# A change to a kernel

A Trainium2 kernel in raw Bass. Each change is traced through the code before it is run; then its result is given, and at the end why.

## The inputs

From the reference program:

~~~python
kernel_name = 'mk_decoder_preln_d4_seqx_r8_5f64c3'
~~~

The reference program's inputs, by name, type and shape:

~~~text
x: float32 [4, 512, 128]
ctx_1024: float32 [4, 77, 128]
mask_BxS2_bk1: bool [4, 77]
L0_attn_W_qkv: float32 [128, 2048]
L0_attn_W_z: float32 [128, 1024]
L0_attn_W_b: float32 [128, 16]
L0_attn_W_a: float32 [128, 16]
L0_attn_dt_bias: float32 [16]
L0_attn_A_log: float32 [16]
L0_attn_conv_w: float32 [2048, 4]
L0_attn_norm_w: float32 [64]
L0_attn_W_out: float32 [1024, 128]
L0_xattn_Wq: float32 [128, 128]
L0_xattn_bq: float32 [128]
L0_xattn_Wk: float32 [128, 128]
L0_xattn_bk: float32 [128]
L0_xattn_Wv: float32 [128, 128]
L0_xattn_bv: float32 [128]
L0_xattn_Wo: float32 [128, 128]
L0_xattn_bo: float32 [128]
L0_ffn_gate_w: float32 [16, 128]
L0_ffn_gate_bias: float32 [16]
L0_ffn_w1: float32 [16, 64, 128]
L0_ffn_w2: float32 [16, 128, 64]
L0_ffn_w3: float32 [16, 64, 128]
L0_ffn_ws1: float32 [64, 128]
L0_ffn_ws2: float32 [128, 64]
L0_ffn_ws3: float32 [64, 128]
L1_attn_c_attn_w: float32 [384, 128]
L1_attn_c_attn_b: float32 [384]
L1_attn_q2l_w: float32 [32, 8]
L1_attn_q2l_b: float32 [32]
L1_attn_kv2l_w: float32 [32, 8]
L1_attn_kv2l_b: float32 [32]
L1_attn_l2o_w: float32 [8, 32]
L1_attn_l2o_b: float32 [8]
L1_attn_wqk_w: float32 [32, 32]
L1_attn_wqk_b: float32 [32]
L1_attn_cproj_w: float32 [128, 128]
L1_attn_cproj_b: float32 [128]
L1_xattn_Wq: float32 [128, 128]
L1_xattn_bq: float32 [128]
L1_xattn_Wk: float32 [128, 128]
L1_xattn_bk: float32 [128]
L1_xattn_Wv: float32 [128, 128]
L1_xattn_bv: float32 [128]
L1_xattn_Wo: float32 [128, 128]
L1_xattn_bo: float32 [128]
L1_ffn_router_DE: float32 [128, 8]
L1_ffn_w1_eDF: float32 [8, 128, 352]
L1_ffn_w3_eDF: float32 [8, 128, 352]
L1_ffn_w2_eFD: float32 [8, 352, 128]
L1_ffn_ws1_DF: float32 [128, 352]
L1_ffn_ws3_DF: float32 [128, 352]
L1_ffn_ws2_FD: float32 [352, 128]
L2_attn_Wk: float32 [128, 128]
L2_attn_Wq: float32 [128, 128]
L2_attn_Wv: float32 [128, 128]
L2_attn_Wo: float32 [128, 128]
L2_attn_bo: float32 [128]
L2_attn_kln_g: float32 [8]
L2_attn_kln_b: float32 [8]
L2_attn_qln_g: float32 [8]
L2_attn_qln_b: float32 [8]
L2_xattn_Wq: float32 [128, 1024]
L2_xattn_Wkv: float32 [128, 2048]
L2_xattn_Wo: float32 [1024, 128]
L2_xattn_bo: float32 [128]
L2_ffn_Wq: float32 [128, 512]
L2_ffn_Wk: float32 [128, 512]
L2_ffn_Wv: float32 [128, 512]
L2_ffn_Wqa: float32 [128, 64]
L2_ffn_Wqb: float32 [64, 512]
L2_ffn_Wka: float32 [128, 64]
L2_ffn_Wkb: float32 [64, 512]
L2_ffn_Wg1a: float32 [128, 16]
L2_ffn_Wg1b: float32 [16, 512]
L2_ffn_bg1: float32 [512]
L2_ffn_Wg2a: float32 [128, 16]
L2_ffn_Wg2b: float32 [16, 512]
L2_ffn_bg2: float32 [512]
L2_ffn_We: float32 [128, 4]
L2_ffn_Wga: float32 [128, 64]
L2_ffn_Wgb: float32 [64, 512]
L2_ffn_norm_w: float32 [64]
L2_ffn_Wo: float32 [512, 128]
L3_attn_W_in: float32 [512, 128]
L3_attn_conv_w: float32 [256, 1, 4]
L3_attn_conv_b: float32 [256]
L3_attn_W_ssm: float32 [258, 256]
L3_attn_A_log: float32 [2]
L3_attn_D_skip: float32 [2]
L3_attn_dt_bias: float32 [2]
L3_attn_W_out: float32 [128, 256]
L3_xattn_weight: float32 [128, 128]
L3_xattn_kp_w: float32 [128, 128]
L3_xattn_kp_b: float32 [128]
L3_ffn_ln_w: float32 [128]
L3_ffn_ln_b: float32 [128]
L3_ffn_router_w: float32 [128, 8]
L3_ffn_gate_w: float32 [8, 128, 256]
L3_ffn_up_w: float32 [8, 128, 256]
L3_ffn_down_w: float32 [8, 256, 128]
L3_ffn_sh_gate: float32 [128, 256]
L3_ffn_sh_up: float32 [128, 256]
L3_ffn_sh_down: float32 [256, 128]
~~~

## The kernel

This version passes the check below. Parts that the changes do not touch are left out, as marked.

~~~python
from contextlib import ExitStack
import numpy as np
import concourse.bass as bass
from concourse import mybir
F32 = mybir.dt.float32
I32 = mybir.dt.int32
BF16 = mybir.dt.bfloat16
U8 = mybir.dt.uint8
ALU = mybir.AluOpType
ACT = mybir.ActivationFunctionType
AX = mybir.AxisListType.X
P = 128
# ... lines 13 to 30 left out
        self.psum = ctx.enter_context(nc.psum_tensor("psum", [P, 8, 512], F32))
# ... lines 32 to 37 left out
    def sem(self, name):
        s = self.half.enter_context(self.nc.semaphore(name))
        self.half_sems.append(s.num)
        return s
# ... lines 42 to 55 left out
    def __init__(self, engine, sem, count=0):
        self.engine, self.sem, self.count = engine, sem, count
# ... lines 58 to 80 left out
        sem = m.pass_sem
# ... lines 82 to 156 left out
        per = P // inter
        tiles = [(None, E * inter, inter)] + [(g, g * P, P) for g in range(E // per)]
    else:
        cuts = [(c, min(P, inter - c)) for c in range(0, inter, P)]
        tiles = [(None, E * inter + c, r) for c, r in cuts]
# ... lines 162 to 168 left out
        sem = lambda n: m.sem(f"{name}_{n}")
# ... lines 170 to 288 left out
def route_grouped(m, lower16, lower4, bias):
    E, G = 16, 4
# ... lines 291 to 308 left out
def route_top1(m, lower):
    E = 8
# ... lines 311 to 319 left out
def cross_attention_stage(m, name, w):
    nc = m.nc
    cut = [(0, 6), (6, 12), (12, 16)]
    with ExitStack() as ctx:
        sb = lambda n, shape, dt=F32: ctx.enter_context(nc.sbuf_tensor(f"{name}_{n}", shape, dt))
        sem = lambda n: m.sem(f"{name}_{n}")
# ... lines 326 to 348 left out
        with nc.Block(no_gpsimd_drain=True) as block:
# ... lines 350 to 400 left out
            def _(dve):
# ... lines 402 to 419 left out
                for t in range(NT):
                    dve.wait_ge(scores_ready, t + 1)
                    base = 3 * (t % 2)
                    part = lambda n: m.psum[:, base + n, 0:(cut[n][1] - cut[n][0]) * S2].rearrange(
# ... lines 424 to 445 left out
def causal_attention(m, name, q_of, k_of, rows_of, v, bank_of, groups, scale, mixed):
# ... lines 447 to 449 left out
    with ExitStack() as ctx:
        sb = lambda n, shape, dt=F32: ctx.enter_context(nc.sbuf_tensor(f"{name}_{n}", shape, dt))
        sem = lambda n: m.sem(f"{name}_{n}")
# ... lines 453 to 469 left out
        with nc.Block(no_gpsimd_drain=True) as block:
# ... lines 471 to 539 left out
            def _(dve):
                chain = Chain(dve, chain_sem)
                for u in range(U + 1):
# ... lines 543 to 547 left out
                    if u >= NT and u % NT == 0 and u // NT <= H:
                        h = u // NT - 1
                        dve.wait_ge(exps_ready, NT * (h + 1))
                        part = total[:, NT * h:NT * (h + 1)]
# ... lines 552 to 561 left out
        sem = lambda n: m.sem(f"{name}_{n}")
# ... lines 563 to 676 left out
        sem = lambda n: m.sem(f"{name}_{n}")
# ... lines 678 to 749 left out
def stage_l2_xattn(m):
    nc, w, name = m.nc, m.weights("l2_xattn"), "l2_xattn"
    W, J = 64, 8
    limit = 5.0 * W ** 0.5
    with ExitStack() as ctx:
        sb = lambda n, shape, dt=F32: ctx.enter_context(nc.sbuf_tensor(f"{name}_{n}", shape, dt))
        sem = lambda n: m.sem(f"{name}_{n}")
# ... lines 757 to 774 left out
        with nc.Block(no_gpsimd_drain=True) as block:
# ... lines 776 to 819 left out
            def _(act):
# ... lines 821 to 826 left out
                for h in range(H):
# ... lines 828 to 832 left out
                    act.activation(prob[:, h % 3, :], clipped[:, h % 2, :], ACT.Exp,
                                   scale=W ** -0.5).then_inc(prob_ready, 1)
# ... lines 835 to 879 left out
def stage_l3_attn(m):
    nc, w, name = m.nc, m.weights("l3_attn"), "l3_attn"
    NH, NS = 2, 64
    with ExitStack() as ctx:
        sb = lambda n, shape, dt=F32: ctx.enter_context(nc.sbuf_tensor(f"{name}_{n}", shape, dt))
        sem = lambda n: m.sem(f"{name}_{n}")
# ... lines 886 to 910 left out
        a_ready = sem("a_ready")
        x_turned = sem("x_turned")
        xd_ready = sem("xd")
        sums_psum = sem("sums")
# ... lines 915 to 920 left out
        with nc.Block(no_gpsimd_drain=True) as block:
            @block.tensor
            def _(pe):
# ... lines 924 to 939 left out
                pe.wait_ge(a_ready, 1)
# ... lines 941 to 989 left out
            def _(dve):
# ... lines 991 to 996 left out
                dve.tensor_tensor(dt_raw[:, :, :], m.psum[:, 6, 0:NT * NH].rearrange("p (t h) -> p t h", h=NH),
                                  w["dt_bias"].unsqueeze(1).to_broadcast([P, NT, NH]), ALU.add).then_inc(dt_added, 1)
# ... lines 999 to 1007 left out
                ins.then_inc(a_ready, 1)
# ... lines 1009 to 1039 left out
        sem = lambda n: m.sem(f"{name}_{n}")
# ... lines 1041 to 1095 left out
def stage_l2_ffn(m):
    nc, w, name = m.nc, m.weights("l2_ffn"), "l2_ffn"
    NV, E, F, W, KD = 5, 4, 4, 64, 512
    HH = 2 * F
    with ExitStack() as ctx:
        sb = lambda n, shape, dt=F32: ctx.enter_context(nc.sbuf_tensor(f"{name}_{n}", shape, dt))
        sem = lambda n: m.sem(f"{name}_{n}")
# ... lines 1103 to 1108 left out
        msb = lambda n, shape, dt=F32: mid.enter_context(nc.sbuf_tensor(f"{name}_{n}", shape, dt))
        logit = msb("logit", [P, NT, E])
        cmp = msb("cmp", [P, 2, NT, E, E])
        top = msb("top", [P, NT])
# ... lines 1113 to 1138 left out
        with nc.Block(no_gpsimd_drain=True) as block:
# ... lines 1140 to 1155 left out
            def _(dve):
# ... lines 1157 to 1159 left out
                over = lambda a: a.unsqueeze(2).to_broadcast([P, NT, E])
                chain.link(dve.tensor_reduce(top[:, :], raw, AX, ALU.max))
                dve.tensor_tensor(logit[:, :, :], raw, over(top[:, :]), ALU.subtract).then_inc(pre_act, 1)
# ... lines 1163 to 1165 left out
                chain.link(dve.tensor_reduce(top[:, :], logit[:, :, :], AX, ALU.add))
                chain.link(dve.reciprocal(top[:, :], top[:, :]))
                chain.link(dve.tensor_tensor(share[:, :, :], own[:, :, :], logit[:, :, :], ALU.mult))
                dve.tensor_tensor(share[:, :, :], share[:, :, :], over(top[:, :]), ALU.mult).then_inc(shares_ready, 1)
# ... lines 1170 to 1179 left out
        sums_psum = sem("sums")
# ... lines 1181 to 1197 left out
        def read(n):
            t, j = divmod(n, NU)
            reads, s = (DVE_READS, by_dve) if j in DVE_READS else (ACT_READS, by_act)
            return s, t * len(reads) + reads.index(j) + 1
        head = lambda h: slice(W * (h % 2), W * (h % 2) + W)
        tok = lambda t: slice(t * P, (t + 1) * P)
        with nc.Block(no_gpsimd_drain=True) as block:
            @block.tensor
            def _(pe):
# ... lines 1207 to 1213 left out
                def by_features(weight, rhs):
                    def emit(bank):
                        for f in range(F):
                            ins = pe.matmul(bank[:, tok(f)], weight[:, tok(f)], rhs, start=True, stop=True)
                        return ins
                    return emit
                def k2_turn(bank):
                    for f in range(F):
                        ins = pe.transpose(bank[:, tok(f)], k2[:, tok(f)], m.ident)
                    return ins
                for t in range(NT):
                    x = m.xnT[:, tok(t)]
                    unit(t, 0, product(low_b[64:81, tok(t)], w["up_b"][64:81, :]))
                    unit(t, 1, product(low_b[96:113, tok(t)], w["up_b"][96:113, :]))
                    unit(t, 2, product(low_a[64:128, tok(t)], w["up_a"][64:128, :]))
# ... lines 1229 to 1232 left out
                    unit(t, 7, by_features(w["up_a"][0:64, :], low_a[0:64, tok(t)]))
# ... lines 1234 to 1237 left out
                    def sums(f):
# ... lines 1239 to 1243 left out
                        gd, ge = gk[:, 0, tok(f)], gk[:, 1, tok(f)]
# ... lines 1245 to 1261 left out
                    def output(f):
# ... lines 1263 to 1272 left out
                        for half in range(2):
                            h = 2 * f + half
                            ins = pe.matmul(m.psum[head(half), OUT, 0:P], v[:, W * h:W * h + W], att[:, h, :],
                                            start=t == 0, stop=True, skip_group_check=True)
# ... lines 1277 to 1289 left out
                    for f in range(F if t < NT - 1 else 0):
# ... lines 1291 to 1294 left out
                        elif f == 1:
# ... lines 1296 to 1299 left out
                        for n in range(NV):
                            dst = m.psum[:, first, tok(n)] if n < 4 else m.psum[:, first + 1, 0:P]
                            ins = pe.matmul(dst, k_out[:, n, tok(f)], v[:, tok(f)], start=True, stop=True)
                        ins.then_inc(kv_psum, 1)
            @block.gpsimd
            def _(pool):
                pool.memset(state[:, :, :, :], 0.0)
                for t in range(NT):
                    over = lambda a: a.unsqueeze(1).to_broadcast([P, E, P])
                    of = lambda a: a[:, t, :].unsqueeze(2).to_broadcast([P, E, P])
                    if t > 0:
                        pool.wait_ge(sums_psum, F * t)
                    pool.tensor_tensor(diag[:, :, :], over(m.ident), of(share), ALU.mult)
                    pool.tensor_tensor(mid_e[:, :, :], over(m.const["centred"]), of(own), ALU.mult)
                    pool.tensor_tensor(half_e[:, :, :], m.const["half_all"].unsqueeze(1).to_broadcast([P, E, 2]),
                                       own[:, t, :].unsqueeze(2).to_broadcast([P, E, 2]), ALU.mult)
                    pool.tensor_tensor(after_e[:, :, :], over(m.const["after"]), of(own),
                                       ALU.mult).then_inc(masks_ready, 1)
                    for f in range(F):
# ... lines 1319 to 1325 left out
                        pool.tensor_tensor(kg[:, s, 1:NV, :], kg[:, s, 1:NV, :], over(k2T[:, f, :]),
                                           ALU.mult).then_inc(k_ready, 1)
                    for f in range(F if 0 < t < NT - 1 else 0):
                        u = F * t + f
                        pool.wait_ge(mid_ready, u - F + 1)
                        pool.tensor_tensor(state[:, f, :, :], state[:, f, :, :],
                                           small[:, u, 1:2 * NV:2].unsqueeze(2).to_broadcast([P, NV, P]),
                                           ALU.mult).then_inc(scaled, 1)
            @block.scalar
            def _(act):
# ... lines 1336 to 1340 left out
                def copy_out(t, f):
                    act.wait_ge(o_psum, F * t + f + 1)
                    act.activation(outT[:, f, tok(t)], m.psum[:, OUT, 0:P], ACT.Copy).then_inc(o_read, 1)
                for t in range(NT):
# ... lines 1345 to 1358 left out
                    take(t, 5, flat(q1T[:, :, :]), scale=W ** -0.5)
                    take(t, 6, flat(k1T[:, :, :]))
                    take(t, 7, flat(q2T[:, :, :]), scale=W ** -0.5)
# ... lines 1362 to 1389 left out
            def _(dve):
                chain = Chain(dve, main_chain)
                for t in range(NT):
                    heads = lambda a: a.rearrange("p (h d) -> p h d", d=W)
                    over = lambda a: a.unsqueeze(2).to_broadcast([P, HH, W])
# ... lines 1395 to 1402 left out
                    for j in range(2):
                        dve.scalar_tensor_tensor(out=gk[:, j, :], in0=bank(j), scalar=0.0, in1=gk_log[:, j, :],
                                                 op0=ALU.min, op1=ALU.subtract).then_inc(by_dve, 1)
                    dve.wait_ge(unit_psum, NU * t + 3)
                    chain.link(dve.tensor_reduce(k2_top[:, :], heads(bank(2)), AX, ALU.max))
                    dve.tensor_tensor(heads(k2[:, :]), heads(bank(2)), over(k2_top[:, :]),
                                      ALU.subtract).then_inc(by_dve, 1)
# ... lines 1410 to 1412 left out
                    dve.tensor_tensor(heads(k2[:, :]), heads(k2[:, :]), over(k2_sum[:, :]), ALU.mult).then_inc(k2_ready, 1)
# ... lines 1414 to 1417 left out
                    def queries(f):
# ... lines 1419 to 1426 left out
                        dve.tensor_tensor(qg[:, s, 1:NV, :], qg[:, s, 1:NV, :],
                                          q2T[:, f, :].unsqueeze(1).to_broadcast([P, E, P]), ALU.mult).then_inc(q_ready, 1)
                        if t > 0:
                            dve.wait_ge(kv_read, F * t)
                            dve.tensor_tensor(state_mid[:, s, :, :], state[:, f, :, :],
                                              small[:, u, 0:2 * NV:2].unsqueeze(2).to_broadcast([P, NV, P]),
# ... lines 1433 to 1454 left out
                    for f in range(F if t < NT - 1 else 0):
# ... lines 1456 to 1460 left out
                        for half in range(2):
                            rows, cols = head(half), slice(W * half, W * half + W)
# ... lines 1463 to 1485 left out
        with nc.Block(no_gpsimd_drain=True) as block:
            @block.tensor
            def _(pe):
                for f in range(F):
                    pe.wait_ge(square_ready, f + 1)
                    pe.matmul(m.bank(f), m.const["blocks"], square[:, f % 2, :], start=True,
                              stop=True).then_inc(var_psum, 1)
                for f in range(F + 1):
                    if f < F:
                        if f >= 2:
                            pe.wait_ge(gate_ready, f - 1)
                        pe.matmul(m.bank(4 + f % 2), w["up_b"][0:64, tok(f)], low_b[0:64, :], start=True,
# ... lines 1498 to 1503 left out
            def _(act):
# ... lines 1505 to 1510 left out
                chain.link(act.activation(rms[:, :, :], m.psum[:, 0:F, :], ACT.Ln, scale=1.0 / W, bias=w["eps"]))
# ... lines 1512 to 1530 left out
def stage_l0_attn(m):
    nc, w, name = m.nc, m.weights("l0_attn"), "l0_attn"
    HV, W, F, L = 16, 64, 4, 6
# ... lines 1534 to 1537 left out
    with ExitStack() as ctx:
        sb = lambda n, shape, dt=F32: ctx.enter_context(nc.sbuf_tensor(f"{name}_{n}", shape, dt))
        sem = lambda n: m.sem(f"{name}_{n}")
        v = sb("v", [P, NT, HV * W])
        mid = ExitStack()
        msb = lambda n, shape, dt=F32: mid.enter_context(nc.sbuf_tensor(f"{name}_{n}", shape, dt))
# ... lines 1544 to 1587 left out
        tok = lambda t: slice(t * P, (t + 1) * P)
        with nc.Block(no_gpsimd_drain=True) as block:
            @block.tensor
            def _(pe):
                for t in range(NT):
                    ins = pe.matmul(m.psum[:, 6, 2 * HV * t:2 * HV * (t + 1)], m.xnT[:, tok(t)], w["ba"],
                                    start=True, stop=True)
                ins.then_inc(gates_psum, 1)
                def norms(i):
# ... lines 1597 to 1600 left out
                    for t in range(NT):
                        ins = pe.matmul(m.psum[:, 6, HV * t + 2 * c:HV * t + 2 * c + 2], sq[:, i % 2, tok(t)],
                                        m.const["halves_rows"], start=True, stop=True)
                    ins.then_inc(sq_psum, 1)
                def turn_v(i):
# ... lines 1606 to 1608 left out
                    for t in range(NT):
                        ins = pe.transpose(m.psum[:, 2 + i % 2, tok(t)], vT[:, i % 2, tok(t)], m.ident)
                    ins.then_inc(v_turned, 1)
                def spread(i):
                    if i == 0:
                        pe.wait_ge(rs_ready, 1)
                        for t in range(NT):
                            ins = pe.transpose(m.psum[0:HV, 6, tok(t)], rs[:, t, :], m.ident)
# ... lines 1617 to 1636 left out
                for f in range(F):
# ... lines 1638 to 1642 left out
                    for t in range(NT):
                        ins = pe.transpose(m.psum[:, 2 + f % 2, tok(t)], kT[:, f, tok(t)], m.ident)
# ... lines 1645 to 1651 left out
            def _(act):
# ... lines 1653 to 1682 left out
                for f in range(F):
                    act.wait_ge(k_turned, f + 1)
                    act.activation(k[:, :, tok(f)], by_tile(m.bank(2 + f % 2)), ACT.Copy).then_inc(k_copied, 1)
# ... lines 1686 to 1689 left out
                for p in range(2):
                    rows = slice(W * p, W * p + W)
# ... lines 1692 to 1705 left out
            def _(dve):
# ... lines 1707 to 1710 left out
                over = lambda a: a.unsqueeze(1).to_broadcast([P, NT, HV])
                dve.tensor_tensor(g_raw[:, :, :], products[:, :, HV:2 * HV], over(w["dt_bias"]),
# ... lines 1713 to 1718 left out
                for n in range(C):
                    if n == NEWTON:
# ... lines 1721 to 1725 left out
                        dve.tensor_scalar(rs[:, :, 0:2 * F], rs[:, :, 0:2 * F], W ** -0.5, None,
# ... lines 1727 to 1737 left out
                chain.link(dve.scalar_tensor_tensor(out=g[:, :, :], in0=g_raw[:, :, :], scalar=0.0,
                                                    in1=g_log[:, :, :], op0=ALU.max, op1=ALU.subtract))
                chain.link(dve.tensor_tensor(g[:, :, :], g[:, :, :], over(a_exp[:, :]), ALU.mult))
                dve.tensor_scalar(g[:, :, :], g[:, :, :], -1.0, None, ALU.mult).then_inc(g_ready, 1)
                dve.wait_ge(e_ready, 1)
                dve.wait_ge(g_ready, 1)
                dve.tensor_tensor(e_end[:, :, :], e_end[:, :, :], beta[:, :, :], ALU.mult)
        pre.close()
# ... lines 1746 to 1755 stand in the diff
        u_end = msb("u_end", [P, 2, 2, W])
        qs = msb("qs", [P, 2, 2, W])
        gu_ready = sem("gu")
# ... lines 1759 to 1765 stand in the diff
        ax_psum = sem("ax_psum")
        ax_ready = sem("ax")
        xx_psum = sem("xx_psum")
        xxT_psum = sem("xxT_psum")
        xl_ready = sem("xl")
        xlT_ready = sem("xlT")
# ... lines 1772 to 1781 left out
        def slots(n):
            fill = {1: [("ks", n - 1)], 2: [("u", n - 1)], 3: [("pu", n - 1)], 4: [("add", n - 1), ("prep", n + 1)],
                    5: [], L: [("turn", n + 1)]}
            for l in range(1, L + 1):
                yield l, [(kind, i) for kind, i in fill[l] if 0 <= i < PAIRS]
        def at(n, l, p):
# ... lines 1788 to 1795 stand in the diff
            @block.tensor
            def _(pe):
                def prep(n):
                    t, f = divmod(n, F)
                    for p in range(2):
                        rows = slice(W * p, W * p + W)
# ... lines 1802 to 1807 left out
                            pe.matmul(sums, m.const["after"], gu[:, p, i, :], start=True, stop=False)
                            pe.matmul(sums, m.later_bf[:, :], m.ident_bf[:, :], start=False, stop=True)
                        pe.matmul(bank[:, 0:P], kT[rows, f, tok(t)], kT[rows, f, tok(t)], start=True, stop=True)
                        pe.matmul(bank[:, P:2 * P], kT[rows, f, tok(t)], qT[rows, f, tok(t)], start=True,
                                  stop=True).then_inc(prep_psum, 1)
                def turn(n):
# ... lines 1814 to 1820 stand in the diff
                    for p in range(2 if t > 0 else 0):
                        rows = slice(W * p, W * p + W)
                        pe.wait_ge(state_ready, 2 * (n - F) + p + 1)
                        pe.wait_ge(o_ready, 2 * n + p - 1)
                        if n - 1 < PAIRS - F:
                            pe.wait_ge(state_ready, 2 * n + p - 1)
                        s = state[rows, f, :, :].rearrange("p i v -> p (i v)")
                        pe.matmul(m.psum[:, 6 + p, 0:P], kT[rows, f, tok(t)], s, start=True, stop=True)
                        pe.matmul(m.psum[:, 6 + p, P:2 * P], qT[rows, f, tok(t)], s, start=True,
                                  stop=True).then_inc(ks_psum, 1)
                def corrected(n):
                    t, f = divmod(n, F)
                    for p in range(2):
                        pe.wait_ge(xlT_ready, at(n, L, p))
                        if t > 0:
                            pe.wait_ge(r_ready, later(n) + p + 1)
                        elif n >= 1:
                            pe.wait_ge(o_ready, 2 * n + p - 1)
                        for i in range(2):
# ... lines 1840 to 1846 stand in the diff
                        pe.wait_ge(u_ready, 2 * n + p + 1)
                        for i in range(2):
                            ins = pe.matmul(m.psum[:, 6 + p, 384 + W * i:384 + W * i + W], ap[:, n % 2, p, PM, i, :],
                                            u_[:, p, i, :], start=True, stop=True)
                        ins.then_inc(pu_psum, 1)
                def add(n):
                    t, f = divmod(n, F)
                    for p in range(2 if t < NT - 1 else 0):
# ... lines 1855 to 1857 left out
                        pe.matmul(m.psum[W * p:W * p + W, 6 + p, 0:P], k[:, t, W * j:W * j + W],
# ... lines 1859 to 1863 left out
                for n in range(PAIRS + 1):
                    s = n % 2
                    for l, work in slots(n):
                        if n < PAIRS:
                            for p in range(2):
                                if l == 1:
# ... lines 1870 to 1881 stand in the diff
                        if n < PAIRS:
                            for p in range(2):
# ... lines 1884 to 1895 stand in the diff
                chain = Chain(act, act_chain)
                def prep(n):
                    t, f = divmod(n, F)
                    for p in range(2):
                        u = 2 * n + p
                        act.wait_ge(prep_psum, u + 1)
                        if n >= 1:
                            act.wait_ge(a_ready, u - 1)
# ... lines 1904 to 1921 left out
                prep(0)
                for n in range(PAIRS + 1):
                    for l, work in slots(n):
                        if n < PAIRS:
                            for p in range(2):
# ... lines 1927 to 1933 stand in the diff
                                fill[kind](i)
# ... lines 1935 to 1940 stand in the diff
                        u = 2 * n + p
                        if n >= 1:
                            pool.wait_ge(prep_psum, u - 1)
                        of = g[:, t, 4 * f + 2 * p:4 * f + 2 * p + 2].unsqueeze(2).to_broadcast([P, 2, P])
                        pool.tensor_tensor(gu[:, p, :, :], over(upto), of, ALU.mult).then_inc(gu_ready, 1)
# ... lines 1946 to 1958 stand in the diff
            def _(dve):
# ... lines 1960 to 1965 stand in the diff
                        u = 2 * n + p
# ... lines 1967 to 1980 stand in the diff
                        u = 2 * n + p
# ... lines 1982 to 1992 stand in the diff
                    for p in range(2 if t > 0 else 0):
                        h = 4 * f + 2 * p
                        dve.wait_ge(ks_psum, later(n) + p + 1)
                        dve.tensor_tensor(qs[:, p, :, :], heads(m.psum[:, 6 + p, P:2 * P]), over(e_g[:, t, h:h + 2]),
                                          ALU.mult)
                        chain.link(dve.tensor_tensor(r[:, p, :, :], heads(m.psum[:, 6 + p, 0:P]),
                                                     over(e_g[:, t, h:h + 2]), ALU.mult))
                        dve.tensor_tensor(r[:, p, :, :], heads(v[:, t, W * h:W * h + 2 * W]), r[:, p, :, :],
                                          ALU.subtract).then_inc(r_ready, 1)
                def corrected(n):
                    t, f = divmod(n, F)
                    for p in range(2 if t < NT - 1 else 0):
# ... lines 2005 to 2008 left out
                        dve.tensor_tensor(u_end[:, p, :, :], u_[:, p, :, :],
                                          over(e_end[:, t, h:h + 2]), ALU.mult).then_inc(u_end_ready, 1)
                def output(n):
                    t, f = divmod(n, F)
                    for p in range(2):
                        h = 4 * f + 2 * p
                        dve.wait_ge(pu_psum, 2 * n + p + 1)
                        o = heads(v[:, t, W * h:W * h + 2 * W])
# ... lines 2017 to 2023 left out
                def add(n):
                    t, f = divmod(n, F)
                    for p in range(2 if t < NT - 1 else 0):
                        rows = slice(W * p, W * p + W)
# ... lines 2028 to 2031 left out
                        for i in range(2):
                            new = m.psum[rows, 6 + p, W * i:W * i + W]
# ... lines 2034 to 2043 left out
                for n in range(PAIRS + 1):
                    for l, work in slots(n):
# ... lines 2046 to 2048 left out
                        if n < PAIRS:
                            for p in range(2):
                                def subtract(which, psum, psum_ready, count, ready):
                                    dve.wait_ge(psum_ready, count)
                                    if l == 1:
                                        dve.wait_ge(x0_ready, 2 * n + p + 1)
                                    else:
                                        dve.wait_ge(ready, count - 2)
# ... lines 2057 to 2064 stand in the diff
        mid.close()
        z = sb("z", [P, 2, HV * W])
        square = sb("square", [P, 2, HV * W])
        var = sb("var", [P, NT * HV])
        rms = sb("rms", [P, NT * HV])
        tmp = sb("tmp", [P, NT * HV])
# ... lines 2071 to 2078 left out
        with nc.Block(no_gpsimd_drain=True) as block:
            @block.tensor
            def _(pe):
                for n in range(2 * NT):
                    t, half = divmod(n, 2)
                    if n >= 2:
                        pe.wait_ge(z_ready, n - 1)
                    pe.matmul(m.bank(n % 2), m.xnT[:, tok(t)], w["z"][:, 512 * half:512 * half + 512], start=True,
                              stop=True).then_inc(z_psum, 1)
                for n in range(2 * NT):
                    t, half = divmod(n, 2)
# ... lines 2090 to 2092 left out
                    for c in range(4):
                        ins = pe.transpose(m.psum[:, 2 + n % 2, tok(c)], v[:, t, tok(4 * half + c)], m.ident)
# ... lines 2095 to 2099 left out
            def _(act):
                for n in range(2 * NT):
                    t, half = divmod(n, 2)
# ... lines 2103 to 2107 left out
                for n in range(2 * NT):
                    t, half = divmod(n, 2)
                    act.wait_ge(y_turned, n + 1)
                    act.activation(yT[:, 4 * half:4 * half + 4, tok(t)],
# ... lines 2112 to 2120 left out
            def _(dve):
                chain = Chain(dve, end_chain)
                for t in range(NT):
                    dve.wait_ge(square_ready, t + 1)
                    chain.link(dve.tensor_reduce(var[:, HV * t:HV * t + HV],
                                                 square[:, t % 2, :].rearrange("p (h v) -> p h v", v=W), AX, ALU.add))
                chain.link(dve.tensor_scalar(var[:, :], var[:, :], 1.0 / W, 1e-6, ALU.mult, ALU.add))
                newton_rsqrt(dve, chain, var[:, :], rms[:, :], tmp[:, :])
                for t in range(NT):
                    o = v[:, t, :].rearrange("p (h v) -> p h v", v=W)
                    chain.link(dve.tensor_tensor(o, o, rms[:, HV * t:HV * t + HV].unsqueeze(2).to_broadcast([P, HV, W]),
# ... lines 2132 to 2145 left out
def program(nc, x_in, context, context_mask, x_out, packed, places):
    with ExitStack() as ctx:
# ... lines 2148 to 2169 left out
        m.const = weights("const")
        m.ident = m.const["ident"]
# ... lines 2172 to 2182 left out
        with nc.Block(no_gpsimd_drain=True) as block:
# ... lines 2184 to 2191 left out
            def _(dve):
                dve.wait_ge(resident, 16 * len(kept))
                dve.tensor_copy(m.ident_bf[:, :], m.ident)
                dve.tensor_copy(m.later_bf[:, :], m.const["later"])
        with nc.Fori(0, B) as b:
# ... lines 2197 to 2199 left out
            with nc.Block(no_gpsimd_drain=True) as block:
# ... lines 2201 to 2210 left out
                def _(pe):
                    pe.wait_ge(ctx_loaded, 32)
                    pe.transpose(m.psum[:, 0, 0:S2], ctx_rows[:, :], m.ident[0:S2, 0:S2]).then_inc(ctx_turned, 1)
# ... lines 2214 to 2256 left out
def pack(parts):
    at, columns = {}, 0
    for key, a in parts:
        at[key] = (columns, a.shape)
        columns += int(np.prod(a.shape[1:]))
    packed = np.zeros((P, columns), np.float32)
    for key, a in parts:
        c, s = at[key]
        packed[:s[0], c:c + int(np.prod(s[1:]))] = a.reshape(s[0], -1)
    return packed, at
def constants():
    i = np.arange(P)
    lower = lambda n: np.broadcast_to(np.tril(np.ones((n, n)), -1), (P, n, n)).astype(np.float32)
    spread = lambda e, rows: np.stack([np.repeat(np.eye(e, dtype=np.float32)[:, g * (P // rows):(g + 1) * (P // rows)], rows, axis=1)
# ... lines 2271 to 2276 left out
    inv_freq = (1.0 / np.float32(10000.0) ** (np.arange(0, 32, 2, dtype=np.float32) / 32)).astype(np.float32)
    angle = np.outer(inv_freq[(i % 32) // 2], np.arange(T, dtype=np.float32)).astype(np.float32)
# ... lines 2279 to 2284 left out
    forward = np.concatenate([real, imag2], axis=1).reshape(NT, P, T).transpose(1, 0, 2)
# ... lines 2286 to 2288 left out
    inverse = np.concatenate([back_re, back_im]).reshape(4, P, T).transpose(1, 0, 2)
    row, col = i[:, None], i[None, :]
    levels = np.stack([(row >> l + 1 == col >> l + 1) & (row >> l < col >> l) for l in range(7)], axis=1)
# ... lines 2292 to 2295 left out
    parts = [("centred", (i[:, None] <= i[None, :]) - in_half[:, None]),
             ("half_all", np.stack([in_half, np.ones(P)], axis=1)), ("blocks", i[:, None] // 64 == i[None, :] // 64),
             ("after", i[:, None] > i[None, :]), ("ones", np.ones((P, P))),
             ("upto", np.arange(T)[None, :] >= i[:, None]), ("later", np.where(i[None, :] > i[:, None], -1e30, 0.0)), ("halves", halves), ("rotate", rotate), ("levels", levels),
             ("halves_rows", i[:, None] // 64 == np.arange(2)), ("quadrant", i[:, None] // 32 == np.arange(4)),
             ("head_rows", i[:, None] // 8 == np.arange(16)), ("cos", np.cos(angle)), ("sin", np.sin(angle)),
             ("ident", np.eye(P)), ("lower16", lower(16)), ("lower8", lower(8)), ("lower4", lower(4)),
             ("spread8", spread(8, P)), ("spread16", spread(16, 64))] + waves
    return [(k, np.asarray(a, np.float32)) for k, a in parts]
def tiles_of(a, rows=P):
    n = -(-a.shape[0] // rows)
    out = np.zeros((P, n, a.shape[1]), np.float32)
    for t in range(n):
        part = a[t * rows:(t + 1) * rows]
        out[:part.shape[0], t] = part
    return out
def experts_pack(spread, router, up, gate, down, s_up, s_gate, s_down, group):
    flat = lambda a, s: np.concatenate([a.transpose(1, 0, 2).reshape(D, -1), s], axis=1)
    if group:
        downs = np.concatenate([tiles_of(s_down), tiles_of(down.reshape(-1, D))], axis=1)
    else:
        downs = np.concatenate([tiles_of(s_down)] + [tiles_of(d) for d in down], axis=1)
# ... lines 2318 to 2321 left out
    const = dict(constants())
# ... lines 2323 to 2349 left out
def pack_l1_attn(i, const):
    g = lambda n: i[f"L1_attn_{n}"]
    def into_latent(w):
        out = np.zeros((P, 4, P), np.float32)
# ... lines 2354 to 2356 left out
    wqk = np.zeros((P, P), np.float32)
    for r in range(4):
        wqk[32 * r:32 * r + 32, 32 * r:32 * r + 32] = g("wqk_w").T
    l2o = np.zeros((P, 4, P), np.float32)
# ... lines 2361 to 2392 left out
        (k, const[k]) for k in ("forward", "inverse", "kernel_re", "kernel_re2", "kernel_im")]
def pack_l2_ffn(i, const):
    g = lambda n: i[f"L2_ffn_{n}"]
    low_b, up_b, one = (np.zeros(s, np.float32) for s in ((P, P), (P, 512), (P, 1)))
    for row, a, b, bias in ((0, "Wga", "Wgb", None), (64, "Wg1a", "Wg1b", "bg1"), (96, "Wg2a", "Wg2b", "bg2")):
# ... lines 2398 to 2400 left out
        if bias:
            up_b[row + rank] = g(bias)
            one[row + rank] = 1.0
    return [("low_a", np.concatenate([g("Wqa"), g("Wka")], axis=1)), ("low_b", low_b), ("one_rows", one),
            ("up_a", np.concatenate([g("Wqb"), g("Wkb")])), ("up_b", up_b), ("wq", g("Wq")), ("wk", g("Wk")),
            ("wv", g("Wv")), ("router", g("We")), ("wo", tiles_of(g("Wo"))), ("eps", np.full((P, 1), 1e-5, np.float32)),
            ("norm_w", np.tile(g("norm_w"), 2)[:, None])]
def pack_l0_attn(i, const):
    g = lambda n: i[f"L0_attn_{n}"]
    rep = lambda a: np.broadcast_to(a[None], (P, a.shape[0]))
# ... lines 2411 to 2417 stand in the diff
         "l2_attn": pack_l2_attn, "l2_xattn": pack_l2_xattn,
         "l0_ffn": pack_l0_ffn, "l1_ffn": pack_l1_ffn, "l3_ffn": pack_l3_ffn, "columns": pack_columns}
def kernel(**inputs):
    import concourse.bacc as bacc
    from concourse.bass_utils import run_bass_kernel_spmd
# ... lines 2423 to 2425 left out
    def dram(name, a, kind="ExternalInput"):
        if kind == "ExternalInput":
            arrays[name] = np.ascontiguousarray(a)
        return nc.dram_tensor(name, a.shape, mybir.dt.from_np(a.dtype), kind=kind).ap()
# ... lines 2430 to 2435 left out
    out = dram("out", np.zeros((B, T, D), np.float32), kind="ExternalOutput")
# ... lines 2437 to 2439 left out
~~~

## The check

Each version is built for the chip and then run in the instruction-level simulator with its race detector on. The run must end, and the outputs must be finite and agree with the reference within bounds. A version can fail by a data race, a semaphore race, a deadlock, NaN or inf, wrong values, a read of memory that it has not written, or a refusal by the build. The simulator fills memory that was never written with NaN and refuses most reads of bytes that still belong to an earlier tile.

## Change 1, to the kernel above

~~~diff
--- before.py
+++ after.py
@@ -1746,10 +1746,12 @@
         gu = msb("gu", [P, 2, 2, P])
         decay = msb("decay", [P, 2, 2, P])
         ap = msb("ap", [P, 2, 2, 2, 2, P])
-        part = msb("part", [P, 2, 2, 2, P])
-        part0 = msb("part0", [P, 2, 2, P])
-        xx = msb("xx", [P, 2, 2, 2, 2, P])
-        ax = msb("ax", [P, 2, 2, P])
+        part = msb("part", [P, 2, 2, 2, W])
+        part0 = msb("part0", [P, 2, 2, W])
+        blocks = msb("blocks", [P, 2, 2, 2, W])
+        xx = msb("xx", [P, 2, 2, 2, 2, W])
+        solved = msb("solved", [P, 2, 2, 2, P])
+        ax = msb("ax", [P, 2, 2, W])
         state = msb("state", [P, F, 2, W])
         r = msb("r", [P, 2, 2, W])
         u_ = msb("u", [P, 2, 2, W])
@@ -1759,7 +1761,9 @@
         prep_psum = sem("prep")
         decay_ready = sem("decay")
         a_ready = sem("a")
+        blocks_ready = sem("blocks")
         part0_ready = sem("part0")
+        cleared = sem("cleared")
         a_turned = sem("a_turned")
         x0_ready = sem("x0")
         part_ready = sem("part")
@@ -1788,8 +1792,12 @@
             return 2 * (L * n + l - 1) + p + 1
         def at_x(n, l, p):
             return 2 * ((L - 1) * n + l - 1) + p + 1
+        def at_part(q, p):
+            n, l = divmod(q, L - 1)
+            return at(n, l + 1, p)
         X, XT = 0, 1
         A, PM = 0, 1
+        BLOCKS = [slice(0, W), slice(W, P)]
         later = lambda n: 2 * (n - F)
         upto = m.const["upto"][:, 0:P]
         with nc.Block(no_gpsimd_drain=True) as block:
@@ -1814,7 +1822,9 @@
                     for p in range(2):
                         pe.wait_ge(part0_ready, 2 * n + p + 1)
                         for i in range(2):
-                            ins = pe.transpose(m.psum[:, 4 + p, tok(i)], part0[:, p, i, :], m.ident)
+                            for b in BLOCKS:
+                                ins = pe.matmul(m.psum[b, 4 + p, W * i:W * i + W], part0[b, p, i, :], w["ident_blocks"][b, :],
+                                                start=True, stop=True)
                         ins.then_inc(a_turned, 1)
                 def ks(n):
                     t, f = divmod(n, F)
@@ -1840,7 +1850,7 @@
                             h = 4 * f + 2 * p + i
                             rhs = v[:, t, W * h:W * h + W] if t == 0 else r[:, p, i, :]
                             ins = pe.matmul(m.psum[:, 6 + p, 256 + W * i:256 + W * i + W],
-                                            xx[:, n % 2, p, XT, i, :], rhs, start=True, stop=True)
+                                            solved[:, n % 2, p, i, :], rhs, start=True, stop=True)
                         ins.then_inc(u_psum, 1)
                 def output(n):
                     for p in range(2):
@@ -1870,12 +1880,19 @@
                                     pe.wait_ge(x0_ready, 2 * n + p + 1)
                                 else:
                                     pe.wait_ge(xl_ready, at_x(n, l - 1, p))
-                                pe.wait_ge(part_ready, at(n, l, p))
+                                if l < L:
+                                    pe.wait_ge(part_ready, at_x(n, l, p))
                                 if n + l > 1:
                                     pe.wait_ge(xlT_ready, at(n, l, p) - 2)
+                                slot = at_x(n, l, 0) // 2 % 2
                                 for i in range(2):
-                                    ins = pe.matmul(m.psum[:, p, tok(i)], part[:, l % 2, p, i, :],
-                                                    xx[:, s, p, X, i, :], start=True, stop=True)
+                                    if l == L:
+                                        ins = pe.matmul(m.psum[BLOCKS[1], p, W * i:W * i + W], ap[BLOCKS[0], s, p, A, i, W:P],
+                                                        xx[BLOCKS[0], s, p, X, i, :], start=True, stop=True)
+                                        continue
+                                    for b in BLOCKS:
+                                        ins = pe.matmul(m.psum[b, p, W * i:W * i + W], part[b, slot, p, i, :],
+                                                        xx[b, s, p, X, i, :], start=True, stop=True)
                                 ins.then_inc(ax_psum, 1)
                         for kind, i in work:
                             fill[kind](i)
@@ -1884,12 +1901,18 @@
                                 pe.wait_ge(ax_ready, at(n, l, p))
                                 if l < L:
                                     for i in range(2):
-                                        ins = pe.matmul(m.psum[:, 2 + p, tok(i)], xx[:, s, p, XT, i, :],
-                                                        ax[:, p, i, :], start=True, stop=True)
+                                        for b in BLOCKS:
+                                            ins = pe.matmul(m.psum[b, 2 + p, W * i:W * i + W], xx[b, s, p, XT, i, :],
+                                                            ax[b, p, i, :], start=True, stop=True)
                                     ins.then_inc(xx_psum, 1)
                                 for i in range(2):
-                                    ins = pe.matmul(m.psum[:, p, tok(2 + i)], ax[:, p, i, :],
-                                                    xx[:, s, p, XT, i, :], start=True, stop=True)
+                                    if l == L:
+                                        ins = pe.matmul(m.psum[BLOCKS[0], p, P + W * i:P + W * i + W], ax[BLOCKS[1], p, i, :],
+                                                        solved[BLOCKS[1], s, p, i, W:P], start=True, stop=True)
+                                        continue
+                                    for b in BLOCKS:
+                                        ins = pe.matmul(m.psum[b, p, P + W * i:P + W * i + W], ax[b, p, i, :],
+                                                        xx[b, s, p, XT, i, :], start=True, stop=True)
                                 ins.then_inc(xxT_psum, 1)
             @block.scalar
             def _(act):
@@ -1927,7 +1950,8 @@
                                 act.wait_ge(ax_psum, at(n, l, p))
                                 if n + l > 1:
                                     act.wait_ge(xxT_psum, at(n, l, p) - 2)
-                                act.activation(ax[:, p, :, :], m.psum[:, p, 0:256].rearrange("p (i t) -> p i t", i=2),
+                                b = BLOCKS[1] if l == L else slice(0, P)
+                                act.activation(ax[b, p, :, :], m.psum[b, p, 0:P].rearrange("p (i t) -> p i t", i=2),
                                                ACT.Copy).then_inc(ax_ready, 1)
                         for kind, i in work:
                             if kind in fill:
@@ -1935,6 +1959,7 @@
             @block.gpsimd
             def _(pool):
                 over = lambda a: a.unsqueeze(1).to_broadcast([P, 2, P])
+                over_block = lambda a: a.unsqueeze(1).to_broadcast([P, 2, W])
                 def sums(n):
                     t, f = divmod(n, F)
                     for p in range(2):
@@ -1946,13 +1971,14 @@
                 sums(0)
                 for n in range(PAIRS):
                     for l, work in slots(n):
-                        for p in range(2):
+                        for p in range(2 if l < L else 0):
+                            q = (L - 1) * n + l - 1
+                            if q >= 2:
+                                pool.wait_ge(ax_psum, at_part(q - 2, p))
                             if l == 1:
-                                pool.wait_ge(a_ready, 2 * n + p + 1)
-                            if 2 * (L * n + l) > 4:
-                                pool.wait_ge(ax_psum, at(n, l, p) - 4)
-                            pool.tensor_tensor(part[:, l % 2, p, :, :], ap[:, n % 2, p, A, :, :],
-                                               over(w["levels"][:, l, :]), ALU.mult).then_inc(part_ready, 1)
+                                pool.wait_ge(blocks_ready, 2 * n + p + 1)
+                            pool.tensor_tensor(part[:, q % 2, p, :, :], blocks[:, n % 2, p, :, :],
+                                               over_block(w["levels"][:, l, :]), ALU.mult).then_inc(part_ready, 1)
                         if l == 1 and n + 1 < PAIRS:
                             sums(n + 1)
             @block.vector
@@ -1960,6 +1986,7 @@
                 chain = Chain(dve, chain_sem)
                 heads = lambda a: a.rearrange("p (i v) -> p i v", i=2)
                 over = lambda a: a.unsqueeze(2).to_broadcast([P, 2, W])
+                dve.memset(solved[:, :, :, :, :], 0.0).then_inc(cleared, 1)
                 def prep(n):
                     t, f = divmod(n, F)
                     for p in range(2):
@@ -1967,14 +1994,19 @@
                         dve.wait_ge(decay_ready, u + 1)
                         if n >= 2:
                             dve.wait_ge(pu_psum, u - 3)
-                            dve.wait_ge(part_ready, at(n - 2, L, p))
+                            dve.wait_ge(part_ready, at_x(n - 2, L - 1, p))
+                            dve.wait_ge(ax_psum, at(n - 2, L, p))
                         dve.tensor_tensor(ap[:, n % 2, p, :, :, :],
                                           decay[:, p, :, :].unsqueeze(1).to_broadcast([P, 2, 2, P]),
                                           m.psum[:, 4 + p, 0:256].rearrange("p (a t) -> p a t", a=2).unsqueeze(2)
                                           .to_broadcast([P, 2, 2, P]), ALU.mult).then_inc(a_ready, 1)
                         dve.wait_ge(a_ready, u + 1)
-                        dve.tensor_tensor(part0[:, p, :, :], ap[:, n % 2, p, A, :, :],
-                                          w["levels"][:, 0, :].unsqueeze(1).to_broadcast([P, 2, P]),
+                        for b in BLOCKS:
+                            ins = dve.tensor_copy(blocks[b, n % 2, p, :, :], ap[b, n % 2, p, A, :, b])
+                        ins.then_inc(blocks_ready, 1)
+                        dve.wait_ge(blocks_ready, u + 1)
+                        dve.tensor_tensor(part0[:, p, :, :], blocks[:, n % 2, p, :, :],
+                                          w["levels"][:, 0, :].unsqueeze(1).to_broadcast([P, 2, W]),
                                           ALU.mult).then_inc(part0_ready, 1)
                 def turn(n):
                     for p in range(2):
@@ -1982,11 +2014,11 @@
                         if n >= 2:
                             dve.wait_ge(u_psum, u - 3)
                         dve.wait_ge(part0_ready, u + 1)
-                        one = m.ident.unsqueeze(1).to_broadcast([P, 2, P])
+                        one = w["ident_blocks"].unsqueeze(1).to_broadcast([P, 2, W])
                         dve.tensor_tensor(xx[:, n % 2, p, XT, :, :], one, part0[:, p, :, :], ALU.subtract)
                         dve.wait_ge(a_turned, u + 1)
                         dve.tensor_tensor(xx[:, n % 2, p, X, :, :], one,
-                                          m.psum[:, 4 + p, 0:256].rearrange("p (i t) -> p i t", i=2),
+                                          m.psum[:, 4 + p, 0:P].rearrange("p (i t) -> p i t", i=2),
                                           ALU.subtract).then_inc(x0_ready, 1)
                 def ks(n):
                     t, f = divmod(n, F)
@@ -2057,8 +2089,24 @@
                                     dst = xx[:, n % 2, p, which, :, :].rearrange("p i t -> p (i t)")
                                     dve.tensor_tensor(dst, dst, psum, ALU.subtract).then_inc(ready, 1)
                                 if l < L:
-                                    subtract(X, m.psum[:, 2 + p, 0:256], xx_psum, at_x(n, l, p), xl_ready)
-                                subtract(XT, m.psum[:, p, 256:512], xxT_psum, at(n, l, p), xlT_ready)
+                                    subtract(X, m.psum[:, 2 + p, 0:P], xx_psum, at_x(n, l, p), xl_ready)
+                                if l < L - 1:
+                                    subtract(XT, m.psum[:, p, P:2 * P], xxT_psum, at(n, l, p), xlT_ready)
+                                elif l == L - 1:
+                                    dve.wait_ge(xxT_psum, at(n, l, p))
+                                    dve.wait_ge(xlT_ready, at(n, l, p) - 2)
+                                    if n == 0:
+                                        dve.wait_ge(cleared, 1)
+                                    for b in BLOCKS:
+                                        ins = dve.tensor_tensor(solved[b, n % 2, p, :, b], xx[b, n % 2, p, XT, :, :],
+                                                                m.psum[b, p, P:2 * P].rearrange("p (i t) -> p i t", i=2),
+                                                                ALU.subtract)
+                                    ins.then_inc(xlT_ready, 1)
+                                else:
+                                    dve.wait_ge(xxT_psum, at(n, L, p))
+                                    dve.tensor_scalar(solved[BLOCKS[0], n % 2, p, :, W:P],
+                                                      m.psum[BLOCKS[0], p, P:2 * P].rearrange("p (i t) -> p i t", i=2),
+                                                      -1.0, None, ALU.mult).then_inc(xlT_ready, 1)
                         for kind, i in work:
                             if kind == "prep":
                                 fill[kind](i)
@@ -2411,7 +2459,7 @@
     return [("qkv", g("W_qkv").reshape(P, 16, P)), ("z", g("W_z")), ("ba", np.concatenate([g("W_b"), g("W_a")], axis=1)),
             ("dt_bias", rep(g("dt_bias"))), ("a_log", rep(g("A_log"))), ("conv_w", tiles_of(g("conv_w"))),
             ("norm_w", np.tile(g("norm_w"), 2)[:, None]), ("out", tiles_of(g("W_out"))),
-            ("levels", const["levels"])]
+            ("levels", np.concatenate([const["levels"][:64, :6, :64]] * 2)), ("ident_blocks", np.tile(np.eye(64, dtype=np.float32), (2, 1)))]
 OWN = ("levels", "spread8", "spread16", "forward", "inverse", "kernel_re", "kernel_re2", "kernel_im")
 PACKS = {"l0_attn": pack_l0_attn, "l2_ffn": pack_l2_ffn, "l3_attn": pack_l3_attn, "l3_xattn": pack_l3_xattn,
          "l0_xattn": pack_xattn("L0_xattn"), "l1_xattn": pack_xattn("L1_xattn"), "l1_attn": pack_l1_attn,
~~~

### Trace

1. Hunks in order.
 - Buffers: `part`, `part0`, `xx` and `ax` shrink from P to W columns; `blocks` [P,2,2,2,W] and `solved` [P,2,2,2,P] are new.
 - Semaphores: `blocks_ready` and `cleared` are new.
 - Helpers: `at_part` and `BLOCKS`.
 - PE `turn`: transposes become block matmuls with `w["ident_blocks"]`, banks 4+p.
 - PE `corrected`: lhsT becomes `solved`.
 - PE levels: 64-row blocks in banks p and 2+p, with a special case at l == L.
 - ACT: copies [P,2,W], or only the upper partitions at L.
 - Pool: makes `part` for l < L only, slot q%2.
 - DVE: memset of `solved`, copy into `blocks`, `turn` on W columns, new branches for L-1 and L.
 - Pack: `levels` is cut to 64 by 6 by 64 and stacked twice; `ident_blocks` is added.

2. Does the algebra still give the same inverse? The old update was ax = part.T @ X and xxT = ax.T @ XT, subtracted from XT. For levels 0 to 5, `(row >> l + 1 == col >> l + 1)` keeps row and column in one 64-block, so A, X and XT are block diagonal. Rows 64..127 have the mask of rows 0..63. `const["levels"][:64, :6, :64]` concatenated twice is [128,6,64], and l runs 0..5 there, so the index is in range.

3. Level 6: row>>6 < col>>6 selects every entry of rows 0..63, columns 64..127. Using `ap[BLOCKS[0], s, p, A, i, W:P]` unmasked is therefore the same matrix A12. The first matmul gives A12.T @ X11, [64,64], on partitions 64..127. The second gives `ax[BLOCKS[1]]`.T @ XT22 = X11.T A12 XT22 on partitions 0..63. DVE multiplies by -1.0 into `solved[BLOCKS[0], ..., W:P]`. The old XT was zero there before level 6, so the sign and place agree.

4. Are the operands legal? At L the contraction rows are 0..63 for both operands of the first matmul and 64..127 for both of the second; the outputs start at 64 and 0. Widths are 64 columns, inside one bank. In `turn`, lhsT `part0[b, p, i, :]` and rhs `w["ident_blocks"][b, :]` share partitions, and part0.T @ I is the transpose. `np.tile(eye(64), (2, 1))` is [128,64]. DVE reads one PSUM input per instruction, Pool reads only SBUF, and the two SBUF inputs of each new op start in the same quadrant.

5. Do `part` slots and counts match? Pool increments twice per q = 5n+l-1, so the (n,l,p) value is 2q+p+1 = `at_x(n,l,p)`, what PE waits for. PE's slot is `at_x(n,l,0)//2%2`: (2q+1)//2 = q, then q%2, the Pool slot. First trips: n=0,l=1 gives q=0, slot 0; n=0,l=5 gives q=4, slot 0; n=1,l=1 gives q=5, slot 1. Rewriting slot 1 at q=5 waits for `at_part(3,p)` = at(0,4,p), the reader of q=3. At q=6, q-2=4 gives at(0,5,p), again the reader. Level 6 reads no `part`, so skipping its production is consistent, including in the last pair.

6. Is `blocks` safe? Both `tensor_copy` follow `dve.wait_ge(a_ready, u + 1)`, and `blocks_ready` reaches u+1 before `part0` or Pool reads. The increment is on the second copy; the Trainium skill's VectorE queue is strict FIFO, and it describes the next op waiting for the pipe to empty, so the second copy's completion covers the first. Before prep(n) rewrites slot n%2, DVE waits for `part_ready` at_x(n-2,5,p), Pool's last read. The `ap` slot has a new reader, PE at L; `dve.wait_ge(ax_psum, at(n - 2, L, p))` covers it, and `pu_psum` covers PM. For n=2 these values are 10, 12 and 2, in their units for p=1 (p=0: 9, 11, 1).

7. Could `part0` be overwritten under PE `turn`? DVE turn(n-1) waits for `a_turned` and precedes prep(n), which sits in slot 4 of pair n-1. PE cannot still be reading.

8. Is the zero block of `solved` written before `corrected` reads it? The memset covers all of both slots; DVE waits `cleared` 1 at n=0,l=5 before its first `xlT_ready` increment for that level. PE's `corrected` waits `xlT_ready` at(n,6,p), which follows. Diagonal blocks come at L-1, the upper right at L, the lower left stays 0.0. The later slot-1 writes follow the same observed wait.

9. Is `solved` reused too soon? The n-2 reader is `corrected(n-2)`; DVE turn(n) waits `u_psum` u-3 = 2(n-2)+p+1, before the L-1 write of pair n. PE at L reads `solved[64:128, W:P]` after its wait on `xlT_ready` at(n,6,p)-2 = at(n,5,p). DVE's L write hits rows 0..63, disjoint, and waits `xxT_psum` anyway.

10. Does `xlT_ready` keep six steps per pair? l=1..4 by `subtract`, l=5 and l=6 once each per p. The l=5 branch waits at(n,5,p)-2 before rereading DVE's own XT. `xl_ready` still gets five. A next-pair PE write to bank p waits at(n,6,p), so DVE has finished its read of the bank.

11. Is ACT's partial copy sound? At L it reads psum rows 64..127, columns 0..127, exactly what PE wrote, into `ax` rows that PE reads. It waits for the preceding `xxT_psum`, so the old readers of `ax` are done. Stale rows 0..63 have no reader.

12. Can the waits cycle? Pool pair n needs DVE prep(n), issued in slot 4 of n-1; that needs decay from sums(n), issued in Pool slot 1 of n-1. The new prep waits name pair n-2, whose results DVE has already consumed.

13. Bank collision: the b=0 and b=1 matmuls use row tiles 0 and 64 into one bank with nothing between them. The Trainium skill's PSUM page quotes the guide against different row tiles in one bank, while its measured error is for one bank × quadrant. These outputs are quadrants 0-1 and 2-3. It leaves some residual risk. On PE, matmuls complete in program order, so the single increment after both covers both.

14. Space: the shrinks total 2048+1024+4096+1024 = 8192 bytes; `blocks` adds 2048 and `solved` 4096. The scratch falls, and `levels` shrinks by more than `ident_blocks` adds.

15. No fault was found. The riskiest new access is PE's unmasked read of `ap` at level 6, closed by `dve.wait_ge(ax_psum, at(n - 2, L, p))`; the row-tile pair in one bank remains the doubt. The forecast is a pass.

Verdict before the run: it passes the check (chance of passing: 83 in 100).

### Result

The version passed the check. It also gave the right result on a Trainium2 chip.

## Why change 1 passed

A near version failed with a data race:

~~~text
PsumBankConflict: PSUM bank conflict (core 0): PE WRITE(psum) and the earlier PE WRITE(psum) both use PSUM bank 6, partitions 64-95, and nothing orders them: the earlier instruction is PE instruction #322 and engine PE is only synchronized with PE instructions through #312. PSUM collision: two Tensor Engine matmuls from different row tiles (stationary operands at SBUF partitions 0 and 64, tiling mode 64x64) write the same PSUM bank quadrant (partitions 64-127 and 64-127) without ordering. The PE array runs different row tiles of one tiling mode concurrently; on trn2 this is NRT error 1004 (PSUM_COLLISION) at 4 or more fp32 columns per matmul and silently wrong sums at 1-2 columns.
[cut]
~~~

From that version to this one (the hunks that bear on the fault; one other is left out):

~~~diff
--- before.py
+++ after.py
@@ -1751,5 +1751,5 @@
         blocks = msb("blocks", [P, 2, 2, 2, W])
         xx = msb("xx", [P, 2, 2, 2, 2, W])
-        corner = msb("corner", [W, 2, 2, 2, W])
+        solved = msb("solved", [P, 2, 2, 2, P])
         ax = msb("ax", [P, 2, 2, W])
         state = msb("state", [P, F, 2, W])
@@ -1764,4 +1764,5 @@
         blocks_ready = sem("blocks")
         part0_ready = sem("part0")
+        cleared = sem("cleared")
         a_turned = sem("a_turned")
         x0_ready = sem("x0")
@@ -1846,17 +1847,9 @@
                         elif n >= 1:
                             pe.wait_ge(o_ready, 2 * n + p - 1)
-                        rhs = lambda i, b: (v[b, t, W * (4 * f + 2 * p + i):W * (4 * f + 2 * p + i) + W] if t == 0
-                                            else r[b, p, i, :])
-                        out = lambda i, b: m.psum[b, 6 + p, 256 + W * i:256 + W * i + W]
-                        top, low = BLOCKS
                         for i in range(2):
-                            pe.matmul(out(i, low), corner[:, n % 2, p, i, :], rhs(i, top), start=i == 0, stop=False,
-                                      skip_group_check=True)
-                        for i in range(2):
-                            pe.matmul(out(i, top), xx[top, n % 2, p, XT, i, :], rhs(i, top), start=True, stop=True,
-                                      skip_group_check=True)
-                        for i in range(2):
-                            ins = pe.matmul(out(i, low), xx[low, n % 2, p, XT, i, :], rhs(i, low), start=False,
-                                            stop=True, skip_group_check=True)
+                            h = 4 * f + 2 * p + i
+                            rhs = v[:, t, W * h:W * h + W] if t == 0 else r[:, p, i, :]
+                            ins = pe.matmul(m.psum[:, 6 + p, 256 + W * i:256 + W * i + W],
+                                            solved[:, n % 2, p, i, :], rhs, start=True, stop=True)
                         ins.then_inc(u_psum, 1)
                 def output(n):
@@ -1994,4 +1987,5 @@
                 heads = lambda a: a.rearrange("p (i v) -> p i v", i=2)
                 over = lambda a: a.unsqueeze(2).to_broadcast([P, 2, W])
+                dve.memset(solved[:, :, :, :, :], 0.0).then_inc(cleared, 1)
                 def prep(n):
                     t, f = divmod(n, F)
@@ -2097,8 +2091,19 @@
                                 if l < L:
                                     subtract(X, m.psum[:, 2 + p, 0:P], xx_psum, at_x(n, l, p), xl_ready)
+                                if l < L - 1:
                                     subtract(XT, m.psum[:, p, P:2 * P], xxT_psum, at(n, l, p), xlT_ready)
+                                elif l == L - 1:
+                                    dve.wait_ge(xxT_psum, at(n, l, p))
+                                    dve.wait_ge(xlT_ready, at(n, l, p) - 2)
+                                    if n == 0:
+                                        dve.wait_ge(cleared, 1)
+                                    for b in BLOCKS:
+                                        ins = dve.tensor_tensor(solved[b, n % 2, p, :, b], xx[b, n % 2, p, XT, :, :],
+                                                                m.psum[b, p, P:2 * P].rearrange("p (i t) -> p i t", i=2),
+                                                                ALU.subtract)
+                                    ins.then_inc(xlT_ready, 1)
                                 else:
                                     dve.wait_ge(xxT_psum, at(n, L, p))
-                                    dve.tensor_scalar(corner[:, n % 2, p, :, :],
+                                    dve.tensor_scalar(solved[BLOCKS[0], n % 2, p, :, W:P],
                                                       m.psum[BLOCKS[0], p, P:2 * P].rearrange("p (i t) -> p i t", i=2),
                                                       -1.0, None, ALU.mult).then_inc(xlT_ready, 1)
~~~

The easiest place to break was `corrected`, once the inverse had been split into 64-row blocks. Here it stays one matmul per head: `solved[:, n % 2, p, i, :]` is the stationary operand over all 128 partitions, with `start=True, stop=True`, so no second row tile meets the same bank quadrants.

The near version summed the lower half in two pieces. `corner` (stationary at partition 0) and `xx[low, ...]` (at 64) both wrote `out(i, low)`, partitions 64-127 of bank 6+p, with no wait between them. The message gives exactly those row tiles, bank 6 and partitions 64-127; the pair is likely these two; of the two writes it numbers only the earlier one, #322. The rule is in the message and in the PSUM skill page: different row tiles of one tiling mode may not write one bank × quadrant unordered.

`solved` needs its lower-left block to be zero. `dve.memset(solved[:, :, :, :, :], 0.0)` and the wait on `cleared` supply it, and the level L-1 and L writes fill the rest before `xlT_ready` reaches `at(n, L, p)`.

Row tiles 0 and 64 still share bank p. In each `for b in BLOCKS` pair they write partitions 0-63 and 64-127. At level L the tiles swap output halves, but `pe.wait_ge(xlT_ready, at(n, l, p) - 2)` orders them after level 5, and the next pair's first level waits for level L.

The trace in hindsight. Step 13 decided it, by separating quadrants 0-1 from 2-3 for the two row tiles; its residual doubt about one shared bank is settled by the simulator pass, and by the separate correct chip run for that run. Its cover is partial: it tests only the `for b in BLOCKS` pairs, not the swapped halves at level L, whose ordering wait is noted only for other purposes in steps 9 and 10. It also does not say that full-height `solved` keeps `corrected` free of two row tiles. Step 15 ranked the `ap` read as riskiest; that read is properly ordered, but the near run points to the row tiles. Steps 5, 6, 8 and 9 recount correctly.

To carry over. When a 128-row matmul is split into 64-row blocks, list for each bank × quadrant the stationary start partition of every write, and require a semaphore wait or an explicit drain wherever two row tiles of one tiling mode meet there, accumulation included.
